# A change to a kernel

A Trainium2 kernel in raw Bass. Each change is traced through the code before it is run; then its result is given, and at the end why.

## The inputs

From the reference program:

~~~python
kernel_name = 'mk_gnn_resnorm_d2_gnn_r32_39ccb6'
~~~

The reference program's inputs, by name, type and shape:

~~~text
x: float32 [50000, 128]
src: int32 [25000]
dst: int32 [25000]
edge_attr_64: float32 [25000, 64]
L0_gnn_Wq: float32 [128, 128]
L0_gnn_bq: float32 [128]
L0_gnn_Wk: float32 [128, 128]
L0_gnn_bk: float32 [128]
L0_gnn_Wv: float32 [128, 128]
L0_gnn_bv: float32 [128]
L0_gnn_Wb: float32 [64, 1]
L0_gnn_bb: float32 [1]
L0_gnn_Wo: float32 [128, 128]
L0_gnn_bo: float32 [128]
L1_gnn_W: float32 [128, 128]
L1_gnn_a: float32 [256, 1]
~~~

## The kernel

This version passes the check below. Parts that the changes do not touch are left out, as marked.

~~~python
import concourse.bass as bass
from concourse import mybir
from contextlib import ExitStack
UNROLL = 4
class Step:
    def __init__(self, off, i=None):
        self.off, self.i = off, i
        self.u, self.w = off % 2, off % 4
        self.g = off if i is None else i * UNROLL + off
    def uses(self, ring):
        count = self.off // ring + 1
        return count if self.i is None else self.i * (UNROLL // ring) + count
    def back(self, k):
        return Step(self.off - k, self.i)
    def runs(self, groups):
        return self.i is not None or 0 <= self.off < groups
# ... lines 17 to 22 stand in the diff
    P = 128
    N, D = x.shape
    NE = src.shape[0]
    ED = edge_attr.shape[1]
    H = 8
    HD = D // H
    G = 4
    TILES = -(-NE // (P * G)) * G
    GROUPS = TILES // G
    EP = P * TILES
    LASTROW = NE - (P - 1) * TILES
    ROWS = (N // P // (GROUPS - 1))
# ... lines 35 to 39 left out
    GW = G * D
# ... lines 41 to 43 left out
    SKIP = 1e5
    SLOPE = 0.2
# ... lines 46 to 52 stand in the diff
        return a.rearrange("(p t) d -> p (t d)", p=P)
    def node_chunk(a, s):
        if s.i is None and s.off == 0:
# ... lines 56 to 59 left out
    with ExitStack() as ctx:
        def sb(name, shape, dt=fp32):
            return ctx.enter_context(nc.sbuf_tensor(name, shape, dt))
        def sem(name):
            return ctx.enter_context(nc.semaphore(name))
        def sems(name, ring):
            return [sem(f"{name}{u}") for u in range(ring)]
        bank = [ctx.enter_context(nc.psum_tensor(f"bank{i}", [P, 512], fp32)) for i in range(8)]
# ... lines 68 to 79 stand in the diff
        v_dst = sb("v_dst", [P, D])
# ... lines 81 to 92 left out
        at_last = sb("at_last", [P, TILES + 2 * G], i32)
        at_last2 = sb("at_last2", [P, TILES + 2 * G], i32)
# ... lines 95 to 99 left out
        edge_in = sb("edge_in", [P, TILES * ED])
# ... lines 101 to 103 left out
        xs = sb("xs", [P, 4, GW])
        xd = sb("xd", [P, 4, GW])
        xsT = sb("xsT", [P, 2, GW])
        xdT = sb("xdT", [P, 2, GW])
        qT = sb("qT", [P, GW])
        prodT = sb("prodT", [P, 2, GW])
# ... lines 110 to 123 left out
        share = sb("share", [P, TILES + G, H])
        ends = sb("ends", [P, 2, H])
# ... lines 126 to 133 stand in the diff
        dot4 = sb("dot4", [P, 4, G])
        yst = sb("yst", [P, G, 6])
# ... lines 136 to 142 left out
        att = sb("att", [P, TILES])
        max_p = sb("max_p", [P, 1])
        max_all = sb("max_all", [1, 1])
# ... lines 146 to 159 stand in the diff
        edges_in = sem("edges_in")
# ... lines 161 to 169 left out
        got_src, got_dst = sems("got_src", 4), sems("got_dst", 4)
# ... lines 171 to 177 stand in the diff
        node_var, node_std, node_ready, node_applied = (
            sem("node_var"), sem("node_std"), sem("node_ready"), sem("node_applied"))
        x1_stored, out_stored = sems("x1_stored", 2), sems("out_stored", 2)
        soft_chain, ends_ready, ends_T = sem("soft_chain"), sem("ends_ready"), sem("ends_T")
# ... lines 182 to 206 stand in the diff
        def wait(eng, s, value):
            if not isinstance(value, int) or value > 0:
                eng.wait_ge(s, value)
        def hold(eng, s, value):
            wait(eng, s, value)
            if not isinstance(value, int):
                eng.sem_inc(held_pool if eng is nc.gpsimd else held_dve, 1)
        def pipeline(eng, body, tail=0):
            for g in range(PEEL):
                body(Step(g))
            with eng.Fori(0, LOOPS, 1) as i:
                for off in range(PEEL, PEEL + UNROLL):
                    body(Step(off, i))
            for g in range(GROUPS, GROUPS + tail):
                body(Step(g))
        class Chain:
            def __init__(self, eng, s, per_step, step=None):
                self.eng, self.sem, self.per, self.k = eng, s, per_step, 0
                self.base = 0 if step is None else step.g * per_step
            def put(self, ins):
                self.k += 1
                assert self.per is None or self.k <= self.per
                ins.then_inc(self.sem, 1)
                return self.k
            def see(self, k):
                hold(self.eng, self.sem, self.base + k)
            def link(self, ins):
                self.see(self.put(ins))
        T = lambda a, u, t: a[:, u, t * D:(t + 1) * D]
        def all_done(eng, sems, each):
            for k, s in enumerate(sems):
                eng.wait_ge(s, 16 * each * ((GROUPS - 1 - k) // len(sems) + 1))
        @block.sync
        def _(sp):
            sp.wait_ge(zeroed, 1)
            sp.dma_start(dst_pad[0:1].rearrange("(a b) -> a b", a=1), sentinel[0:1, 0:1]).then_inc(pad_in, 16)
            sp.dma_start(dst_pad[NE + 1:EP + 2].rearrange("(a b) -> a b", a=1),
                         sentinel[0:1, 1:EP + 2 - NE]).then_inc(pad_in, 16)
# ... lines 245 to 254 left out
            sp.wait_ge(pad_in, 48)
# ... lines 256 to 266 stand in the diff
            sp.dma_start(edge_in[0:head, :], ev).then_inc(attr_in, 16)
            sp.dma_start(edge_in[head:P - 1, :], edge_attr[head * TILES:(P - 1) * TILES, :]
# ... lines 269 to 271 left out
            def stage2(s):
# ... lines 273 to 276 left out
                if b.runs(GROUPS):
                    wait(sp, got_dst[b.w], b.uses(4) * 16 * G)
                    sp.dma_start(edge_view(xd_rows)[:, bass.ds(b.g * GW, GW)], xd[:, b.w, :]).then_inc(xd_stored[b.w], 16)
# ... lines 280 to 285 stand in the diff
                if b.runs(GROUPS):
                    n = chunk_parts(b)
                    wait(sp, node_twice, b.g + 1)
# ... lines 289 to 298 stand in the diff
                    sp.dma_start(edge_view(x1d_rows)[:, bass.ds(b.g * GW, GW)], res[:, b.w, :]).then_inc(x1d_stored[b.w], 16)
# ... lines 300 to 314 stand in the diff
            all_done(sp, out_stored, 1)
            all_done(sp, e_scat, G)
            sp.wait_ge(f_scat, 16)
        @block.gpsimd
        def _(pool):
            pool.memset(sentinel[:, :], N).then_inc(built, 1)
            pool.wait_ge(built, 1)
            pool.memset(sentinel[:, 0:1], -1).then_inc(zeroed, 1)
# ... lines 323 to 336 stand in the diff
            pool.affine_select(out=head_sel[:, :], in_=head_sel[:, :], compare_op=ALU.is_ge, fill=0.0,
                               base=HD - 1, pattern=[[HD, H]], channel_multiplier=-1).then_inc(built, 1)
            def rows(tile, u, t):
                return tile[:, u, t * D:(t + 1) * D]
            def gather(tile, table, idx, u, t, done):
                pool.indirect_dma_start(out=rows(tile, u, t), out_offset=None, in_=table,
                                        in_offset=bass.IndirectOffsetOnAxis(ap=idx, axis=0))\
                    .then_inc(done, 16)
            def scatter(table, tile, idx, u, t, done):
                pool.indirect_dma_start(out=table, out_offset=bass.IndirectOffsetOnAxis(ap=idx, axis=0),
                                        in_=rows(tile, u, t), in_offset=None,
                                        bounds_check=N - 1, oob_is_err=False).then_inc(done, 16)
# ... lines 349 to 358 left out
            def stage4(s):
                hold(pool, c_applied, s.g + 1)
                for t in range(G):
                    scatter(x1_table, res, idx_slot[:, s.w, t:t + 1], s.w, t, c_scat[s.w])
            pipeline(pool, stage4)
            all_done(pool, c_scat, G)
# ... lines 365 to 371 stand in the diff
            gather_c = pool.indirect_dma_start(out=x1c[:, :], out_offset=None, in_=x1_table,
                                               in_offset=bass.IndirectOffsetOnAxis(ap=carry_idx[:, 0:1], axis=0))
            gather_c.then_inc(f_got, 16)
            all_done(pool, out_stored, 1)
            def stage7(s):
                hold(pool, e_applied, s.g + 1)
# ... lines 378 to 384 stand in the diff
        @block.tensor
        def _(pe):
            mm, tr = nc.tensor.matmul, nc.tensor.transpose
            pe.wait_ge(consts_in, 16 * 13)
            pe.wait_ge(built, 4)
            tr(bank[0][:, 0:P], w1[:, :], ident[:, :]).then_inc(w1T_done, 1)
            pe.wait_ge(w1T_sb, 1)
            pe.wait_ge(prep, 1)
# ... lines 393 to 425 stand in the diff
                tr(bank[0][0:H, P:2 * P], ends[:, 1, :], ident[:, :]).then_inc(ends_T, 1)
# ... lines 427 to 460 stand in the diff
            mm(bank[3][:, 0:1], ones[0:1, :], max_all[:, :], start=True, stop=True).then_inc(max_b, 1)
            pe.wait_ge(exp_done, 1)
            mm(bank[4][:, 0:1], ones[:, :], exp_sum[:, :], start=True, stop=True)
# ... lines 464 to 490 stand in the diff
            act.wait_ge(w1T_done, 1)
            fn(w1T[:, :], bank[0][:, 0:P], ACT.Copy).then_inc(w1T_sb, 1)
            def stage2(s):
                b = s.back(1)
                if b.runs(GROUPS):
# ... lines 496 to 498 left out
                    var = nmv[0:n, b.u, :, 1]
# ... lines 500 to 510 stand in the diff
                    fn(qT[:, :], bank[4][:, :], ACT.Identity, bias=bcol[:, 0:1]).then_inc(q_sb, 1)
                    wait(act, node_ready, b.g + 1)
                    wait(act, x1_stored[b.u], b.back(2).uses(2) * 16)
                    wait(act, node_twice, b.g - 1)
                    for r in range(ROWS):
                        cols = slice(r * D, (r + 1) * D)
# ... lines 517 to 522 stand in the diff
                act.wait_ge(args_ready, k + 1)
# ... lines 524 to 569 stand in the diff
            all_done(act, x1d_stored, 1)
            all_done(act, c_scat, G)
            def stage7(s):
                b = s.back(3)
# ... lines 574 to 595 stand in the diff
            fn(total[:, :], y[:, 0, 0:D], ACT.Identity, bias=ysc[:, 0, 1, 0:1], scale=ysc[:, 0, 0, 0:1])\
                .then_inc(f_act, 1)
        @block.vector
        def _(dve):
            v = nc.vector
            chain = Chain(dve, prep_chain, None)
# ... lines 602 to 609 left out
            v.memset(share[:, TILES:, :], 0.0)
            v.memset(carry_row[:, 1, 0:1], 0.0)
            dve.wait_ge(consts_in, 16 * 13)
# ... lines 613 to 618 stand in the diff
            v.tensor_scalar(dst_cl[:, :], cur, float(N - 1), None, ALU.min)
# ... lines 620 to 647 left out
            v.tensor_copy(v_dst[:, :], bank[1][:, D:2 * D]).then_inc(prep, 1)
            def fetch_indices(s, both, ready):
                at = bass.ds((s.g + 2) * G, G)
                w = (s.w + 2) % 4
                last = v.tensor_copy(idx_slot[:, w, 0:G], src_tab[:, at])
                if both:
                    last = v.tensor_copy(idx_slot[:, w, G:2 * G], dst_tab[:, at])
                last.then_inc(ready, 1)
            def stage2(s):
                b, d = s.back(1), s.back(2)
                if b.runs(GROUPS):
                    nb = chunk_parts(b)
                    fin = Chain(dve, node_fin_chain, 1, b)
                    k = nsc[0:nb, b.w, :, :]
# ... lines 662 to 671 stand in the diff
                        .then_inc(node_ready, 1)
                if s.runs(GROUPS):
                    wait(dve, got_src[d.w], d.uses(4) * 16 * G)
                    wait(dve, got_dst[d.w], d.uses(4) * 16 * G)
# ... lines 676 to 680 left out
                    yv = node_in[0:n, s.u, :].rearrange("p (r d) -> p r d", r=ROWS)
                    product = ec.put(v.tensor_tensor(mul, edge_in[:, cols].rearrange("p (t e) -> p t e", t=G),
                                                     wb_row[:, :].unsqueeze(1).to_broadcast([P, G, ED]), ALU.mult))
                    wait(dve, node_loaded[s.u], s.uses(2) * 16)
                    biased = c.put(v.tensor_tensor(yv, yv, bo_row[0:n, :].unsqueeze(1).to_broadcast([n, ROWS, D]),
                                                   ALU.add))
                    ec.see(product)
                    total_e = ec.put(v.tensor_reduce(edge_bias[:, s.w, 0, :], mul, AX, ALU.add))
                    c.see(biased)
# ... lines 690 to 695 stand in the diff
                if d.runs(GROUPS):
                    wait(dve, s_done, d.g + 1)
                    wait(dve, bias_ready, d.g + 1)
                    v.scalar_tensor_tensor(score[:, :, bass.ds(d.g * G, G)],
# ... lines 700 to 702 left out
                                           ALU.mult, ALU.add).then_inc(score_done, 1)
                if s.runs(GROUPS):
                    c.see(stats)
                    for r in range(ROWS):
                        last = v.bn_aggr(nmv[0:n, s.u, r, :], nst[0:n, r, :])
                    last.then_inc(node_var, 1)
                if d.runs(GROUPS):
                    nd = chunk_parts(d)
                    rows = lambda a: a[0:nd, d.u, :].rearrange("p (r d) -> p r d", r=ROWS)
                    wait(dve, node_applied, d.g + 1)
                    wait(dve, out_stored[d.u], d.back(2).uses(2) * 16)
# ... lines 714 to 747 left out
            v.tensor_tensor_scan(carry_row[:, 1, 1:P + 1], factor_row[:, :], bank[0][0:H, 0:P], 0.0,
                                 ALU.mult, ALU.add).then_inc(row_ready, 1)
# ... lines 750 to 754 left out
            v.tensor_tensor(share[:, 0:TILES, :].rearrange("p t h -> p h t"), run_sum[:, :, :], decay[:, :, :],
                            ALU.mult)\
                .then_inc(share_done, 1)
            def invert(b, chain_sem, std_ready, applied):
                c = Chain(dve, chain_sem, 1, b)
                wait(dve, std_ready, b.g + 1)
                wait(dve, applied, b.g - 1)
                c.put(v.reciprocal(ysc[:, b.u, 0, :], ystd[:, b.u, :]))
                return c
            def shift(b, c, stats_done):
# ... lines 765 to 777 stand in the diff
                    last = v.bn_aggr(ymv[:, b.u, t, :], yst[:, t, :])
                return last
            def dot(rows, vector, b, dot_sem):
                for t in range(G):
                    last = v.tensor_tensor_reduce(out=dots[:, t * D:(t + 1) * D], in0=T(rows, b.w, t), in1=vector[:, :],
                                                  scale=1.0, scalar=0.0, op0=ALU.mult, op1=ALU.add,
                                                  accum_out=dot4[:, b.w, t:t + 1])
                last.then_inc(dot_sem, 1)
            def keep_dots(scores, b, dot_sem, done):
# ... lines 787 to 818 stand in the diff
            fetch_indices(Step(-2), False, d_idx)
            fetch_indices(Step(-1), False, d_idx)
            def stage5(s):
                wait(dve, d_got[s.w], s.uses(4) * 16 * G)
                fetch_indices(s, False, d_idx)
                wait(dve, d_chain, s.g)
                dot(xs, v_src, s, d_chain)
                keep_dots(s_src, s, d_chain, d_done)
# ... lines 827 to 829 left out
            dve.wait_ge(d_done, GROUPS)
# ... lines 831 to 837 left out
            v.tensor_scalar(neg_max[:, :], bank[3][:, 0:1], -1.0, None, ALU.mult).then_inc(neg_ready, 1)
# ... lines 839 to 841 left out
            v.tensor_scalar(att[:, :], att[:, :], inv_sum[:, :], None, ALU.mult).then_inc(att_ready, 1)
            def stage7(s):
                a, b, i = s.back(1), s.back(2), s.back(3)
                rec, own = Chain(dve, r_chain, G, s), Chain(dve, own_chain, G, a)
                def running(t):
                    if not s.runs(GROUPS):
                        return
                    if t:
                        rec.see(t)
# ... lines 851 to 857 stand in the diff
                                                   T(xa, s.u, t), ALU.mult, ALU.add))
                def kept(t):
                    if a.runs(GROUPS):
                        wait(dve, own_chain, a.g * G + t)
                        own.put(v.scalar_tensor_tensor(part[:, :], T(agg, a.u, t),
                                                       first_last[:, bass.ds(a.g * G + t, 1)], part[:, :],
# ... lines 864 to 882 stand in the diff
                kept(1)
# ... lines 884 to 893 left out
            dve.wait_ge(f_pe, 1)
            v.tensor_tensor_scan(carryT[:, 1:P + 1], chunkrow[:, :], bank[4][:, 0:P], 0.0, ALU.mult, ALU.add)\
# ... lines 896 to 908 stand in the diff
_INS = ["x", "src", "dst", "edge_attr_64", "L0_gnn_Wq", "L0_gnn_bq", "L0_gnn_Wk", "L0_gnn_bk", "L0_gnn_Wv",
# ... lines 910 to 924 left out
~~~

## The check

Each version is built for the chip and then run in the instruction-level simulator with its race detector on. The run must end, and the outputs must be finite and agree with the reference within bounds. A version can fail by a data race, a semaphore race, a deadlock, NaN or inf, wrong values, a read of memory that it has not written, or a refusal by the build. The simulator fills memory that was never written with NaN and refuses most reads of bytes that still belong to an earlier tile.

## Change 1, to the kernel above

~~~diff
--- before.py
+++ after.py
@@ -17,6 +17,7 @@
 def gnn_kernel(nc, x, src, dst, edge_attr, Wq, bq, Wk, bk, Wv, bv, Wb, bb, Wo, bo, W1, a1, out):
     fp32 = mybir.dt.float32
     i32 = mybir.dt.int32
+    bf16 = mybir.dt.bfloat16
     ALU = mybir.AluOpType
     ACT = mybir.ActivationFunctionType
     AX = mybir.AxisListType.X
@@ -46,7 +47,8 @@
     CH = H * TILES
     xd_rows = nc.dram_tensor("xd_rows", (EP, D), fp32).ap()
     x1d_rows = nc.dram_tensor("x1d_rows", (EP, D), fp32).ap()
-    xs_rows = nc.dram_tensor("xs_rows", (EP, D), fp32).ap()
+    v_rows = nc.dram_tensor("v_rows", (EP, D), fp32).ap()
+    h_rows = nc.dram_tensor("h_rows", (EP, D), fp32).ap()
     x1_table = nc.dram_tensor("x1_table", (N, D), fp32).ap()
     dst_pad = nc.dram_tensor("dst_pad", (EP + 2,), i32)
     def edge_view(a):
@@ -68,12 +70,16 @@
         ident = sb("ident", [P, P])
         ones = sb("ones", [P, P])
         head_sel = sb("head_sel", [P, H])
-        expand = sb("expand", [G * H, G, D])
         wq, wk, wv, wo, w1, w1T = (sb(n, [P, D]) for n in ("wq", "wk", "wv", "wo", "w1", "w1T"))
-        bcol = sb("bcol", [P, 3])
+        bcol = sb("bcol", [P, 2])
         bb_col = sb("bb_col", [P, 1])
         wb_row = sb("wb_row", [P, ED])
-        bo_row = sb("bo_row", [P, D])
+        bias_rows = sb("bias_rows", [P, 2, D])
+        bias_high, bias_mid = sb("bias_high", [P, 2, D], bf16), sb("bias_mid", [P, 2, D], bf16)
+        bias_rest = sb("bias_rest", [P, 2, D])
+        bias_parts = sb("bias_parts", [96, 2, D], bf16)
+        ones_bf = sb("ones_bf", [96, P], bf16)
+        bo_row = bias_rows[:, 1, :]
         a_col = sb("a_col", [P, 2])
         a_wide = sb("a_wide", [P, 2, P])
         v_src = sb("v_src", [P, D])
@@ -126,8 +132,6 @@
         factor_row = sb("factor_row", [H, P])
         carry_row = sb("carry_row", [H, 2, P + 1])
         carry_in = sb("carry_in", [P, H])
-        share_slot = sb("share_slot", [P, 2, G * H])
-        shareT = sb("shareT", [G * H, 2, P])
         y = sb("y", [P, 2, GW])
         res = sb("res", [P, 4, GW])
         dots = sb("dots", [P, GW])
@@ -146,14 +150,14 @@
         neg_max = sb("neg_max", [P, 1])
         exp_sum = sb("exp_sum", [P, 1])
         inv_sum = sb("inv_sum", [P, 1])
-        vT, hT, xa, agg, aggT = (edge_in[:, k * 2 * GW:(k + 1) * 2 * GW].rearrange("p (u w) -> p u w", u=2)
-                                 for k in range(5))
+        hv, hT, xa, agg = (edge_in[:, k * 2 * GW:(k + 1) * 2 * GW].rearrange("p (u w) -> p u w", u=2)
+                           for k in range(4))
+        v_out, v_in, h_out, h_in = y, xs, xd, xs
         part = sb("part", [P, D])
         diag = sb("diag", [P, P])
         chunkrow = sb("chunkrow", [P, P])
         carryT = sb("carryT", [P, P + 1])
         total = sb("total", [P, D])
-        totalT = sb("totalT", [P, D])
         x1c = sb("x1c", [P, D])
         consts_in = sem("consts_in")
         pad_in = sem("pad_in")
@@ -171,7 +175,8 @@
         xT_done, xT_sb = sem("xT_done"), sem("xT_sb")
         qk_done, q_sb = sem("qk_done"), sem("q_sb")
         prod_done, s_done, score_done = sem("prod_done"), sem("s_done"), sem("score_done")
-        xd_stored = sems("xd_stored", 4)
+        xd_stored, v_stored = sems("xd_stored", 4), sems("v_stored", 2)
+        v_mm, v_sb = sem("v_mm"), sem("v_sb")
         node_twice, bias_ready = sem("node_twice"), sem("bias_ready")
         bias_chain, node_chain = sem("bias_chain"), sem("node_chain")
         node_loaded = sems("node_loaded", 2)
@@ -182,25 +187,22 @@
         row_ready, carry_T = sem("row_ready"), sem("carry_T")
         args_ready, exps_done = sem("args_ready"), sem("exps_done")
         share_done = sem("share_done")
-        xd_back = sems("xd_back", 4)
-        share_cp = sem("share_cp")
-        vx_T, vx_Tsb, shT_sb = sem("vx_T"), sem("vx_Tsb"), sem("shT_sb")
-        v_mm, v_sb, x_mm, h_done, o_mm = sem("v_mm"), sem("v_sb"), sem("x_mm"), sem("h_done"), sem("o_mm")
+        xd_back, v_back = sems("xd_back", 4), sems("v_back", 4)
+        hv_done, hv_T, hv_Tsb, o_mm = sem("hv_done"), sem("hv_T"), sem("hv_Tsb"), sem("o_mm")
         c_var, c_std, c_fin_chain, node_fin_chain = sem("c_var"), sem("c_std"), sem("c_fin_chain"), sem("node_fin_chain")
         e_var, e_std, e_fin_chain = sem("e_var"), sem("e_std"), sem("e_fin_chain")
         c_chain, c_stats, c_applied, sd_chain, sd_done = (
             sem("c_chain"), sem("c_stats"), sem("c_applied"), sem("sd_chain"), sem("sd_done"))
         c_y = sem("c_y")
         c_scat, x1d_stored = sems("c_scat", 4), sems("x1d_stored", 4)
-        d_idx, d_got, d_chain, d_done, xs_stored = sem("d_idx"), sems("d_got", 4), sem("d_chain"), sem("d_done"), sems("xs_stored", 4)
+        d_idx, d_got, d_chain, d_done = sem("d_idx"), sems("d_got", 4), sem("d_chain"), sem("d_done")
+        d_T, d_Tsb, h_mm, h_sb, h_stored = sem("d_T"), sem("d_Tsb"), sem("h_mm"), sem("h_sb"), sems("h_stored", 4)
         att_chain, max_col, max_T, max_one, max_b = (
             sem("att_chain"), sem("max_col"), sem("max_T"), sem("max_one"), sem("max_b"))
         neg_ready, exp_done, sum_b, att_ready = sem("neg_ready"), sem("exp_done"), sem("sum_b"), sem("att_ready")
-        xs_back, x1d_back = sems("xs_back", 4), sems("x1d_back", 4)
+        h_back, x1d_back = sems("h_back", 4), sems("x1d_back", 4)
         xa_done, r_chain, own_chain = sem("xa_done"), sem("r_chain"), sem("own_chain")
-        e_T, e_Tsb, e_mm, e_chain, e_stats, e_applied = (
-            sem("e_T"), sem("e_Tsb"), sem("e_mm"), sem("e_chain"), sem("e_stats"), sem("e_applied"))
-        e_y = sem("e_y")
+        e_y, e_chain, e_stats, e_applied = sem("e_y"), sem("e_chain"), sem("e_stats"), sem("e_applied")
         e_scat = sems("e_scat", 4)
         f_dve, f_pe, f_act, f_got, f_scat = sem("f_dve"), sem("f_pe"), sem("f_act"), sem("f_got"), sem("f_scat")
         block = ctx.enter_context(nc.Block())
@@ -256,11 +258,13 @@
             sp.dma_start(dst_raw[:, :], bass.AP(dst_pad, 0, [[TILES, P], [1, TILES + 2]])).then_inc(edges_in, 16)
             for tile, w in ((wq, Wq), (wk, Wk), (wv, Wv), (wo, Wo), (w1, W1)):
                 sp.dma_start(tile[:, :], w).then_inc(consts_in, 16)
-            for c, b in enumerate((bq, bk, bv)):
+            for c, b in enumerate((bq, bk)):
                 sp.dma_start(bcol[:, c:c + 1], b.rearrange("(p a) -> p a", a=1)).then_inc(consts_in, 16)
             sp.dma_start(bb_col[:, :], bb.rearrange("(p a) -> p a", a=1).to_broadcast([P, 1])).then_inc(consts_in, 16)
             sp.dma_start(wb_row[:, :], Wb.rearrange("e a -> a e").to_broadcast([P, ED])).then_inc(consts_in, 16)
-            sp.dma_start(bo_row[:, :], bo.rearrange("(a d) -> a d", a=1).to_broadcast([P, D])).then_inc(consts_in, 16)
+            for c, b in enumerate((bv, bo)):
+                sp.dma_start(bias_rows[:, c, :], b.rearrange("(a d) -> a d", a=1).to_broadcast([P, D]))\
+                    .then_inc(consts_in, 16)
             for c in range(2):
                 sp.dma_start(a_col[:, c:c + 1], a1[c * D:(c + 1) * D, :]).then_inc(consts_in, 16)
             ev = edge_attr[0:head * TILES, :].rearrange("(p t) e -> p (t e)", p=head)
@@ -280,6 +284,8 @@
                 b = s.back(2)
                 if b.runs(GROUPS):
                     n = chunk_parts(b)
+                    wait(sp, v_sb, b.g + 1)
+                    sp.dma_start(edge_view(v_rows)[:, bass.ds(b.g * GW, GW)], v_out[:, b.u, :]).then_inc(v_stored[b.u], 16)
                     wait(sp, node_applied, b.g + 1)
                     sp.dma_start(node_chunk(x1_table, b), node_x1[0:n, b.u, :]).then_inc(x1_stored[b.u], 16)
                 b = s.back(3)
@@ -289,10 +295,13 @@
                     sp.dma_start(node_chunk(out, b), node_out[0:n, b.u, :]).then_inc(out_stored[b.u], 16)
             pipeline(sp, stage2, 3)
             all_done(sp, xd_stored, 1)
+            all_done(sp, v_stored, 1)
             def stage4(s):
                 if s.runs(GROUPS):
                     wait(sp, c_y, s.g - 3)
                     sp.dma_start(xd[:, s.w, :], edge_view(xd_rows)[:, bass.ds(s.g * GW, GW)]).then_inc(xd_back[s.w], 16)
+                    wait(sp, hv_done, s.g - 3)
+                    sp.dma_start(v_in[:, s.w, :], edge_view(v_rows)[:, bass.ds(s.g * GW, GW)]).then_inc(v_back[s.w], 16)
                 b = s.back(5)
                 if b.runs(GROUPS):
                     wait(sp, c_applied, b.g + 1)
@@ -300,15 +309,17 @@
             sp.wait_ge(score_done, GROUPS)
             pipeline(sp, stage4, 5)
             def stage5(s):
-                wait(sp, d_got[s.w], s.uses(4) * 16 * G)
-                sp.dma_start(edge_view(xs_rows)[:, bass.ds(s.g * GW, GW)], xs[:, s.w, :]).then_inc(xs_stored[s.w], 16)
-            pipeline(sp, stage5)
-            all_done(sp, xs_stored, 1)
+                b = s.back(2)
+                if b.runs(GROUPS):
+                    wait(sp, h_sb, b.g + 1)
+                    sp.dma_start(edge_view(h_rows)[:, bass.ds(b.g * GW, GW)], h_out[:, b.w, :]).then_inc(h_stored[b.w], 16)
+            pipeline(sp, stage5, 2)
+            all_done(sp, h_stored, 1)
             all_done(sp, x1d_stored, 1)
             sp.wait_ge(d_done, GROUPS)
             def stage7(s):
                 wait(sp, xa_done, s.g - 3)
-                sp.dma_start(xs[:, s.w, :], edge_view(xs_rows)[:, bass.ds(s.g * GW, GW)]).then_inc(xs_back[s.w], 16)
+                sp.dma_start(h_in[:, s.w, :], edge_view(h_rows)[:, bass.ds(s.g * GW, GW)]).then_inc(h_back[s.w], 16)
                 wait(sp, e_y, s.g - 3)
                 sp.dma_start(xd[:, s.w, :], edge_view(x1d_rows)[:, bass.ds(s.g * GW, GW)]).then_inc(x1d_back[s.w], 16)
             pipeline(sp, stage7)
@@ -323,14 +334,10 @@
             pool.memset(src_tab[:, :], 0)
             pool.memset(edge_in[:, LASTROW * ED:TILES * ED], 0.0).then_inc(zeroed, 1)
             pool.memset(ident[:, :], 0.0)
-            pool.memset(expand[:, :, :], 0.0)
             pool.memset(head_sel[:, :], 1.0).then_inc(built, 1)
             pool.wait_ge(built, 2)
             pool.affine_select(out=ident[:, :], in_=ident[:, :], compare_op=ALU.not_equal, fill=1.0,
                                base=0, pattern=[[-1, P]], channel_multiplier=1)
-            ex = expand[:, :, :].rearrange("q t (h c) -> q t h c", h=H)
-            pool.affine_select(out=ex, in_=ex, compare_op=ALU.not_equal, fill=1.0,
-                               base=0, pattern=[[-H, G], [-1, H], [0, HD]], channel_multiplier=1)
             pool.affine_select(out=head_sel[:, :], in_=head_sel[:, :], compare_op=ALU.is_ge, fill=0.0,
                                base=0, pattern=[[-HD, H]], channel_multiplier=1).then_inc(built, 1)
             pool.wait_ge(built, 3)
@@ -365,7 +372,7 @@
             def stage5(s):
                 hold(pool, d_idx, s.g + 1)
                 hold(pool, d_done, s.g - 3)
-                hold(pool, xs_stored[s.w], s.back(4).uses(4) * 16)
+                hold(pool, d_T, s.g - 3)
                 for t in range(G):
                     gather(xs, x1_table, idx_slot[:, s.w, t:t + 1], s.w, t, d_got[s.w])
             pipeline(pool, stage5)
@@ -378,7 +385,7 @@
                 for t in range(G):
                     scatter(out, res, idx_slot[:, s.w, t:t + 1], s.w, t, e_scat[s.w])
             pipeline(pool, stage7)
-            pool.wait_ge(f_act, 3)
+            pool.wait_ge(f_act, 2)
             pool.indirect_dma_start(out=out, out_offset=bass.IndirectOffsetOnAxis(ap=carry_idx[:, 1:2], axis=0),
                                     in_=total[:, :], in_offset=None,
                                     bounds_check=N - 1, oob_is_err=False).then_inc(f_scat, 16)
@@ -393,33 +400,42 @@
             for c in range(2):
                 last = mm(bank[1][:, c * D:(c + 1) * D], a_wide[:, c, :], w1T[:, :], start=True, stop=True)
             last.then_inc(v_done, 1)
+            def add_bias(to, k):
+                mm(to[:, :], ones_bf[:, :], bias_parts[:, k, :].unsqueeze(1).to_broadcast([96, G, D]),
+                   start=True, stop=False)
             def stage2(s):
-                if s.runs(GROUPS):
-                    wait(pe, got_src[s.w], s.uses(4) * 16 * G)
-                    wait(pe, got_dst[s.w], s.uses(4) * 16 * G)
-                    wait(pe, xT_sb, s.g * 2)
+                d, b = s.back(2), s.back(1)
+                if d.runs(GROUPS):
+                    wait(pe, prod_done, d.g + 1)
+                    wait(pe, score_done, d.g - 1)
                     for t in range(G):
-                        tr(bank[2][:, t * P:(t + 1) * P], T(xs, s.w, t), ident[:, :])
-                    for t in range(G):
-                        last = tr(bank[3][:, t * P:(t + 1) * P], T(xd, s.w, t), ident[:, :])
-                    last.then_inc(xT_done, 1)
-                b = s.back(1)
+                        last = mm(bank[6 + d.u][:, t * H:(t + 1) * H], prodT[:, d.u, t * P:(t + 1) * P],
+                                  head_sel[:, :], start=True, stop=True)
+                    last.then_inc(s_done, 1)
                 if b.runs(GROUPS):
                     wait(pe, xT_sb, b.g * 2 + 2)
                     wait(pe, q_sb, b.g)
                     wait(pe, prod_done, b.g)
                     mm(bank[4][:, :], wq[:, :], xsT[:, b.u, :], start=True, stop=True)
                     mm(bank[5][:, :], wk[:, :], xdT[:, b.u, :], start=True, stop=True).then_inc(qk_done, 1)
-                b = s.back(2)
-                if b.runs(GROUPS):
-                    wait(pe, prod_done, b.g + 1)
-                    wait(pe, score_done, b.g - 1)
+                    wait(pe, v_sb, b.g - 1)
+                    add_bias(bank[b.u], 0)
                     for t in range(G):
-                        last = mm(bank[6 + b.u][:, t * H:(t + 1) * H], prodT[:, b.u, t * P:(t + 1) * P],
-                                  head_sel[:, :], start=True, stop=True)
-                    last.then_inc(s_done, 1)
+                        last = mm(bank[b.u][:, t * D:(t + 1) * D], T(xdT, b.u, t), wv[:, :], start=False,
+                                  stop=t == G - 1)
+                    last.then_inc(v_mm, 1)
+                if s.runs(GROUPS):
+                    wait(pe, xT_sb, s.g * 2)
+                    wait(pe, got_src[s.w], s.uses(4) * 16 * G)
+                    for t in range(G):
+                        tr(bank[2][:, t * P:(t + 1) * P], T(xs, s.w, t), ident[:, :])
+                    wait(pe, got_dst[s.w], s.uses(4) * 16 * G)
+                    for t in range(G):
+                        last = tr(bank[3][:, t * P:(t + 1) * P], T(xd, s.w, t), ident[:, :])
+                    last.then_inc(xT_done, 1)
             pe.wait_ge(prep, 2)
             pipeline(pe, stage2, 2)
+            pe.wait_ge(v_sb, GROUPS)
             for k in range(2):
                 pe.wait_ge(ends_ready, k + 1)
                 tr(bank[0][0:H, 0:P], ends[:, 0, :], ident[:, :])
@@ -427,34 +443,38 @@
                 pe.wait_ge(row_ready, k + 1)
                 tr(bank[1][:, 0:H], carry_row[:, k, 0:P], ident[0:H, 0:H]).then_inc(carry_T, 1)
             def stage4(s):
-                if s.runs(GROUPS):
-                    wait(pe, xd_back[s.w], s.uses(4) * 16)
-                    wait(pe, vx_Tsb, s.g)
+                b = s.back(1)
+                if b.runs(GROUPS):
+                    wait(pe, hv_Tsb, b.g + 1)
+                    wait(pe, c_y, b.g - 1)
+                    add_bias(bank[b.u], 1)
                     for t in range(G):
-                        tr(bank[2][:, t * P:(t + 1) * P], T(xd, s.w, t), ident[:, :])
-                    wait(pe, shT_sb, s.g)
-                    wait(pe, share_cp, s.g + 1)
-                    tr(bank[3][0:G * H, 0:P], share_slot[:, s.u, :], ident[:, :]).then_inc(vx_T, 1)
+                        last = mm(bank[b.u][:, t * D:(t + 1) * D], T(hT, b.u, t), wo[:, :], start=False,
+                                  stop=t == G - 1)
+                    last.then_inc(o_mm, 1)
+                if s.runs(GROUPS):
+                    wait(pe, hv_done, s.g + 1)
+                    wait(pe, hv_Tsb, s.g - 1)
+                    for t in range(G):
+                        last = tr(bank[2 + s.u][:, t * P:(t + 1) * P], T(hv, s.u, t), ident[:, :])
+                    last.then_inc(hv_T, 1)
+            pe.wait_ge(share_done, 1)
+            pipeline(pe, stage4, 1)
+            def stage5(s):
                 b = s.back(1)
                 if b.runs(GROUPS):
-                    wait(pe, vx_Tsb, b.g + 1)
-                    wait(pe, v_sb, b.g - 1)
-                    mm(bank[4 + b.u][:, :], wv[:, :], xdT[:, b.u, :], start=True, stop=True).then_inc(v_mm, 1)
-                    wait(pe, shT_sb, b.g + 1)
-                    wait(pe, h_done, b.g - 1)
+                    wait(pe, d_Tsb, b.g + 1)
+                    wait(pe, h_sb, b.g - 1)
                     for t in range(G):
-                        last = mm(bank[6 + b.u][:, t * P:(t + 1) * P], expand[:, t, :], shareT[:, b.u, :],
-                                  start=True, stop=True)
-                    last.then_inc(x_mm, 1)
-                b = s.back(2)
-                if b.runs(GROUPS):
-                    wait(pe, h_done, b.g + 1)
-                    wait(pe, c_y, b.g - 1)
+                        last = mm(bank[4 + b.u][:, t * D:(t + 1) * D], T(xsT, b.u, t), w1[:, :], start=True, stop=True)
+                    last.then_inc(h_mm, 1)
+                if s.runs(GROUPS):
+                    wait(pe, d_got[s.w], s.uses(4) * 16 * G)
+                    wait(pe, d_Tsb, s.g - 1)
                     for t in range(G):
-                        last = mm(bank[b.u][:, t * D:(t + 1) * D], T(hT, b.u, t), wo[:, :], start=True, stop=True)
-                    last.then_inc(o_mm, 1)
-            pe.wait_ge(share_done, 1)
-            pipeline(pe, stage4, 2)
+                        last = tr(bank[6 + s.u][:, t * P:(t + 1) * P], T(xs, s.w, t), ident[:, :])
+                    last.then_inc(d_T, 1)
+            pipeline(pe, stage5, 1)
             pe.wait_ge(max_col, 1)
             tr(bank[2][0:1, 0:P], max_p[:, :], ident[:, :]).then_inc(max_T, 1)
             pe.wait_ge(max_one, 1)
@@ -464,27 +484,15 @@
             mm(bank[5][:, 0:P], ones[:, :], diag[:, :], start=True, stop=True).then_inc(sum_b, 1)
             pe.wait_ge(att_ready, 1)
             def stage7(s):
-                b = s.back(1)
-                if b.runs(GROUPS):
-                    wait(pe, e_Tsb, b.g + 1)
-                    wait(pe, e_y, b.g - 1)
-                    for t in range(G):
-                        last = mm(bank[b.u][:, t * D:(t + 1) * D], T(aggT, b.u, t), w1[:, :], start=True, stop=True)
-                    last.then_inc(e_mm, 1)
-                if s.runs(GROUPS):
-                    wait(pe, r_chain, (s.g + 1) * G)
-                    wait(pe, e_Tsb, s.g - 1)
-                    for t in range(G):
-                        last = tr(bank[2 + s.u][:, t * P:(t + 1) * P], T(agg, s.u, t), ident[:, :])
-                    last.then_inc(e_T, 1)
-            pipeline(pe, stage7, 1)
+                wait(pe, x1d_back[s.w], s.uses(4) * 16)
+                wait(pe, e_applied, s.g - 3)
+                mm(bank[s.w][:, :], ident[:, :], xd[:, s.w, :], start=True, stop=False)
+                wait(pe, r_chain, (s.g + 1) * G)
+                mm(bank[s.w][:, :], ident[:, :], agg[:, s.u, :], start=False, stop=True).then_inc(e_y, 1)
+            pipeline(pe, stage7)
             tr(bank[4][:, 0:P], T(agg, (GROUPS - 1) % 2, G - 1), ident[:, :]).then_inc(f_pe, 1)
             pe.wait_ge(f_dve, 1)
             tr(bank[5][:, 0:P], carryT[:, 0:P], ident[:, :]).then_inc(f_pe, 1)
-            pe.wait_ge(f_dve, 2)
-            tr(bank[6][:, 0:P], total[:, :], ident[:, :]).then_inc(f_pe, 1)
-            pe.wait_ge(f_act, 1)
-            mm(bank[7][:, 0:D], totalT[:, :], w1[:, :], start=True, stop=True).then_inc(f_pe, 1)
         @block.scalar
         def _(act):
             fn = nc.scalar.activation
@@ -500,11 +508,6 @@
                     fn(nstd[0:n, b.u, 0, :], var, ACT.Sqrt, bias=eps_cols[0:n, 0:1])
                     fn(nstd[0:n, b.u, 1, :], var, ACT.Sqrt, bias=eps_cols[0:n, 1:2], scale=1.0 + EPS)\
                         .then_inc(node_std, 1)
-                if s.runs(GROUPS):
-                    wait(act, xT_done, s.g + 1)
-                    wait(act, qk_done, s.g - 1)
-                    fn(xsT[:, s.u, :], bank[2][:, :], ACT.Copy).then_inc(xT_sb, 1)
-                    fn(xdT[:, s.u, :], bank[3][:, :], ACT.Copy).then_inc(xT_sb, 1)
                 if b.runs(GROUPS):
                     wait(act, qk_done, b.g + 1)
                     wait(act, prod_done, b.g)
@@ -517,6 +520,14 @@
                         last = fn(node_x1[0:n, b.u, cols], node_in[0:n, b.u, cols], ACT.Identity,
                                   bias=nsc[0:n, b.w, 2, r:r + 1], scale=nsc[0:n, b.w, 0, r:r + 1])
                     last.then_inc(node_applied, 1)
+                    wait(act, v_mm, b.g + 1)
+                    wait(act, v_stored[b.u], b.back(2).uses(2) * 16)
+                    fn(v_out[:, b.u, :], bank[b.u][:, :], ACT.Copy).then_inc(v_sb, 1)
+                if s.runs(GROUPS):
+                    wait(act, xT_done, s.g + 1)
+                    wait(act, v_mm, s.g - 1)
+                    fn(xsT[:, s.u, :], bank[2][:, :], ACT.Copy).then_inc(xT_sb, 1)
+                    fn(xdT[:, s.u, :], bank[3][:, :], ACT.Copy).then_inc(xT_sb, 1)
             act.wait_ge(consts_in, 16 * 13)
             pipeline(act, stage2, 1)
             for k in range(3):
@@ -524,46 +535,44 @@
                 e = (weight, decay, tmp)[k]
                 fn(e[:, :, :], e[:, :, :], ACT.Exp).then_inc(exps_done, 1)
             act.wait_ge(share_done, 1)
-            def apply(b, stats, done, at, first_free):
+            def apply(b, rows, stats, done, at, first_free):
                 wait(act, stats, b.g + 1)
                 first_free()
                 fn(idx_slot[:, b.w, 0:G], at[:, bass.ds(b.g * G, G)], ACT.Copy)
                 for t in range(G):
-                    last = fn(T(res, b.w, t), T(y, b.u, t), ACT.Identity,
+                    last = fn(T(res, b.w, t), rows[:, t * D:(t + 1) * D], ACT.Identity,
                               bias=ysc[:, b.u, 1, t:t + 1], scale=ysc[:, b.u, 0, t:t + 1])
                 last.then_inc(done, 1)
             def deviation(b, var_ready, std_ready, stats):
                 wait(act, var_ready, b.g + 1)
                 wait(act, stats, b.g - 1)
                 fn(ystd[:, b.u, :], ymv[:, b.u, :, 1], ACT.Sqrt, bias=eps_cols[:, 0:1]).then_inc(std_ready, 1)
-            def copy_shares(off, step):
-                u = (step.off + off) % 2
-                fn(share_slot[:, u, :].rearrange("p (t h) -> p t h", t=G), share[:, bass.ds((step.g + off) * G, G), :],
-                   ACT.Copy).then_inc(share_cp, 1)
-            copy_shares(0, Step(0))
             def stage4(s):
-                b = s.back(3)
+                b, a = s.back(3), s.back(1)
                 if b.runs(GROUPS):
                     deviation(b, c_var, c_std, c_stats)
-                if s.runs(GROUPS):
-                    wait(act, vx_T, s.g + 1)
-                    wait(act, v_mm, s.g - 1)
-                    fn(xdT[:, s.u, :], bank[2][:, :], ACT.Copy).then_inc(vx_Tsb, 1)
-                    copy_shares(1, s)
-                    wait(act, x_mm, s.g - 1)
-                    fn(shareT[:, s.u, :], bank[3][0:G * H, 0:P], ACT.Copy).then_inc(shT_sb, 1)
-                a = s.back(1)
                 if a.runs(GROUPS):
-                    wait(act, v_mm, a.g + 1)
-                    wait(act, h_done, a.g - 1)
-                    fn(vT[:, a.u, :], bank[4 + a.u][:, :], ACT.Identity, bias=bcol[:, 2:3]).then_inc(v_sb, 1)
+                    wait(act, hv_T, a.g + 1)
+                    wait(act, o_mm, a.g - 1)
+                    fn(hT[:, a.u, :], bank[2 + a.u][:, :], ACT.Copy).then_inc(hv_Tsb, 1)
                 if b.runs(GROUPS):
                     def free():
                         wait(act, sd_done, b.g - 3)
                         wait(act, x1d_stored[b.w], b.back(4).uses(4) * 16)
                         wait(act, c_scat[b.w], b.back(4).uses(4) * 16 * G)
-                    apply(b, c_stats, c_applied, at_last, free)
+                    apply(b, y[:, b.u, :], c_stats, c_applied, at_last, free)
             pipeline(act, stage4, 3)
+            def stage5(s):
+                b = s.back(1)
+                if s.runs(GROUPS):
+                    wait(act, d_T, s.g + 1)
+                    wait(act, h_mm, s.g - 1)
+                    fn(xsT[:, s.u, :], bank[6 + s.u][:, :], ACT.Copy).then_inc(d_Tsb, 1)
+                if b.runs(GROUPS):
+                    wait(act, h_mm, b.g + 1)
+                    wait(act, h_stored[b.w], b.back(4).uses(4) * 16)
+                    fn(h_out[:, b.w, :], bank[4 + b.u][:, :], ACT.Copy).then_inc(h_sb, 1)
+            pipeline(act, stage5, 1)
             act.wait_ge(neg_ready, 1)
             fn(att[:, :], logit[:, :], ACT.Exp, bias=neg_max[:, :], accum_out=exp_sum[:, :]).then_inc(exp_done, 1)
             act.wait_ge(att_ready, 1)
@@ -574,22 +583,15 @@
                 if b.runs(GROUPS):
                     deviation(b, e_var, e_std, e_stats)
                 if s.runs(GROUPS):
-                    wait(act, xs_back[s.w], s.uses(4) * 16)
+                    wait(act, h_back[s.w], s.uses(4) * 16)
                     wait(act, r_chain, (s.g - 1) * G)
                     for t in range(G):
-                        last = fn(T(xa, s.u, t), T(xs, s.w, t), ACT.Copy, scale=att[:, bass.ds(s.g * G + t, 1)])
+                        last = fn(T(xa, s.u, t), T(h_in, s.w, t), ACT.Copy, scale=att[:, bass.ds(s.g * G + t, 1)])
                     last.then_inc(xa_done, 1)
-                a = s.back(1)
-                if a.runs(GROUPS):
-                    wait(act, e_T, a.g + 1)
-                    wait(act, e_mm, a.g - 1)
-                    fn(aggT[:, a.u, :], bank[2 + a.u][:, :], ACT.Copy).then_inc(e_Tsb, 1)
-                if b.runs(GROUPS):
-                    apply(b, e_stats, e_applied, at_last2,
+                if b.runs(GROUPS):
+                    apply(b, bank[b.w], e_stats, e_applied, at_last2,
                           lambda: wait(act, e_scat[b.w], b.back(4).uses(4) * 16 * G))
             pipeline(act, stage7, 3)
-            act.wait_ge(f_pe, 3)
-            fn(totalT[:, :], bank[6][:, 0:P], ACT.Copy).then_inc(f_act, 1)
             act.wait_ge(f_dve, 3)
             fn(ystd[:, 0, 0:1], ymv[:, 0, 0, 1:2], ACT.Sqrt, bias=eps_cols[:, 0:1]).then_inc(f_act, 1)
             act.wait_ge(f_dve, 4)
@@ -613,6 +615,14 @@
             for c in range(2):
                 last = v.tensor_copy(a_wide[:, c, :], a_col[:, c:c + 1].to_broadcast([P, P]))
             last.then_inc(prep, 1)
+            v.memset(bias_parts[:, :, :], 0.0)
+            v.memset(ones_bf[:, :], 1.0)
+            chain.link(v.tensor_copy(bias_high[:, :, :], bias_rows[:, :, :]))
+            v.tensor_copy(bias_parts[0:1, :, :], bias_high[0:1, :, :])
+            chain.link(v.tensor_tensor(bias_rest[:, :, :], bias_rows[:, :, :], bias_high[:, :, :], ALU.subtract))
+            chain.link(v.tensor_copy(bias_mid[:, :, :], bias_rest[:, :, :]))
+            v.tensor_copy(bias_parts[32:33, :, :], bias_mid[32:33, :, :])
+            v.tensor_tensor(bias_parts[64:65, :, :], bias_rest[64:65, :, :], bias_mid[64:65, :, :], ALU.subtract)
             dve.wait_ge(edges_in, 16)
             chain.link(v.tensor_copy(dst_f[:, :], dst_raw[:, :]))
             cur, prv, nxt = dst_f[:, 1:TILES + 1], dst_f[:, 0:TILES], dst_f[:, 2:TILES + 2]
@@ -662,10 +672,6 @@
                     wait(dve, node_std, b.g + 1)
                     wait(dve, node_twice, b.g - 3)
                     inverse = fin.put(v.reciprocal(k[:, 0:2], nstd[0:nb, b.u, :, :]))
-                    wait(dve, q_sb, b.g + 1)
-                    wait(dve, s_done, b.g - 1)
-                    v.scalar_tensor_tensor(prodT[:, b.u, :], bank[5][:, :], bcol[:, 1:2], qT[:, :],
-                                           ALU.add, ALU.mult).then_inc(prod_done, 1)
                     fin.see(inverse)
                     v.tensor_tensor(k[:, 3], nstd[0:nb, b.u, 0, :], k[:, 1], ALU.mult)
                     v.scalar_tensor_tensor(k[:, 2], nmv[0:nb, b.u, :, 0], -1.0, k[:, 0], ALU.mult, ALU.mult)\
@@ -690,6 +696,12 @@
                     for r in range(ROWS):
                         last = v.bn_stats(nst[0:n, r, :], node_in[0:n, s.u, r * D:(r + 1) * D])
                     stats = c.put(last)
+                if b.runs(GROUPS):
+                    wait(dve, q_sb, b.g + 1)
+                    wait(dve, s_done, b.g - 1)
+                    v.scalar_tensor_tensor(prodT[:, b.u, :], bank[5][:, :], bcol[:, 1:2], qT[:, :],
+                                           ALU.add, ALU.mult).then_inc(prod_done, 1)
+                if s.runs(GROUPS):
                     ec.see(total_e)
                     v.tensor_scalar(edge_bias[:, s.w, 1, :], edge_bias[:, s.w, 0, :], bb_col[:, :], None, ALU.add)\
                         .then_inc(bias_ready, 1)
@@ -765,13 +777,9 @@
                 c.see(1)
                 v.scalar_tensor_tensor(ysc[:, b.u, 1, :], ymv[:, b.u, :, 0], -1.0, ysc[:, b.u, 0, :],
                                        ALU.mult, ALU.mult).then_inc(stats_done, 1)
-            def residual(b, o_ready, y_done, applied):
-                wait(dve, o_ready, b.g + 1)
-                wait(dve, applied, b.g - 1)
-                v.tensor_tensor(y[:, b.u, :], xd[:, b.w, :], bank[b.u][:, :], ALU.add).then_inc(y_done, 1)
-            def moments(b, tiles):
+            def moments(b, rows, tiles):
                 for t in tiles:
-                    last = v.bn_stats(yst[:, t, :], T(y, b.u, t))
+                    last = v.bn_stats(yst[:, t, :], rows[:, t * D:(t + 1) * D])
                 return last
             def combine(b, tiles):
                 for t in tiles:
@@ -787,32 +795,35 @@
                 wait(dve, dot_sem, b.g + 1)
                 v.tensor_copy(scores[:, bass.ds(b.g * G, G)], dot4[:, b.w, :]).then_inc(done, 1)
             def stage4(s):
-                a, b, i, d = s.back(1), s.back(2), s.back(3), s.back(4)
+                b, i, d = s.back(2), s.back(3), s.back(4)
+                if s.runs(GROUPS):
+                    wait(dve, v_back[s.w], s.uses(4) * 16)
+                    wait(dve, hv_T, s.g - 1)
+                    v.tensor_tensor(hv[:, s.u, :].rearrange("p (q c) -> p q c", c=HD),
+                                    v_in[:, s.w, :].rearrange("p (q c) -> p q c", c=HD),
+                                    share[:, bass.ds(s.g * G, G), :].rearrange("p t h -> p (t h)").unsqueeze(2)
+                                    .to_broadcast([P, G * H, HD]), ALU.mult).then_inc(hv_done, 1)
                 if i.runs(GROUPS):
                     inverse = invert(i, c_fin_chain, c_std, c_applied)
-                if a.runs(GROUPS):
-                    wait(dve, v_sb, a.g + 1)
-                    wait(dve, x_mm, a.g + 1)
-                    wait(dve, o_mm, a.g - 1)
-                    v.tensor_tensor(hT[:, a.u, :], vT[:, a.u, :], bank[6 + a.u][:, :], ALU.mult).then_inc(h_done, 1)
+                if b.runs(GROUPS):
+                    wait(dve, o_mm, b.g + 1)
+                    wait(dve, xd_back[b.w], b.uses(4) * 16)
+                    wait(dve, c_applied, b.g - 1)
+                    v.tensor_tensor(y[:, b.u, :], xd[:, b.w, :], bank[b.u][:, :], ALU.add).then_inc(c_y, 1)
                 if i.runs(GROUPS):
                     shift(i, inverse, c_stats)
-                if b.runs(GROUPS):
-                    residual(b, o_mm, c_y, c_applied)
                 if d.runs(GROUPS):
                     wait(dve, c_applied, d.g + 1)
                     wait(dve, sd_chain, d.g)
                     dot(res, v_dst, d, sd_chain)
                 if b.runs(GROUPS):
-                    c = Chain(dve, c_chain, 2, b)
-                    yv = y[:, b.u, :].rearrange("p (t d) -> p t d", t=G)
+                    c = Chain(dve, c_chain, 1, b)
                     wait(dve, c_y, b.g + 1)
-                    biased = c.put(v.tensor_tensor(yv, yv, bo_row[:, :].unsqueeze(1).to_broadcast([P, G, D]), ALU.add))
+                    stats = c.put(moments(b, y[:, b.u, :], range(G)))
                 if d.runs(GROUPS):
                     keep_dots(s_dst, d, sd_chain, sd_done)
                 if b.runs(GROUPS):
-                    c.see(biased)
-                    c.link(moments(b, range(G)))
+                    c.see(stats)
                     combine(b, range(G)).then_inc(c_var, 1)
             pipeline(dve, stage4, 4)
             all_done(dve, c_scat, G)
@@ -851,7 +862,7 @@
                         prev = T(agg, s.u, t - 1)
                     else:
                         wait(dve, xa_done, s.g + 1)
-                        wait(dve, e_T, s.g - 1)
+                        wait(dve, e_y, s.g - 1)
                         wait(dve, r_chain, s.g * G)
                         prev = T(agg, 1 - s.u, G - 1)
                     rec.put(v.scalar_tensor_tensor(T(agg, s.u, t), prev, same_prev[:, bass.ds(s.g * G + t, 1)],
@@ -864,19 +875,16 @@
                                                        ALU.mult, ALU.add))
                 if i.runs(GROUPS):
                     inverse = invert(i, e_fin_chain, e_std, e_applied)
-                if b.runs(GROUPS):
-                    wait(dve, x1d_back[b.w], b.uses(4) * 16)
-                    residual(b, e_mm, e_y, e_applied)
+                running(0)
                 if i.runs(GROUPS):
                     shift(i, inverse, e_stats)
-                running(0)
                 if b.runs(GROUPS):
                     wait(dve, e_y, b.g + 1)
-                    moments(b, (0, 1))
+                    moments(b, bank[b.w], (0, 1))
                 running(1)
                 if b.runs(GROUPS):
                     c = Chain(dve, e_chain, 1, b)
-                    c.put(moments(b, (2, 3)))
+                    c.put(moments(b, bank[b.w], (2, 3)))
                 running(2)
                 kept(0)
                 running(3)
@@ -896,13 +904,13 @@
                 .then_inc(f_dve, 1)
             dve.wait_ge(f_pe, 2)
             v.tensor_tensor(total[:, :], part[:, :], bank[5][:, 0:P], ALU.add).then_inc(f_dve, 1)
-            dve.wait_ge(f_pe, 4)
+            dve.wait_ge(f_dve, 2)
             dve.wait_ge(f_got, 16)
             dve.wait_ge(e_applied, GROUPS)
-            c.link(v.tensor_tensor(y[:, 0, 0:D], x1c[:, :], bank[7][:, 0:D], ALU.add))
+            c.link(v.tensor_tensor(y[:, 0, 0:D], x1c[:, :], total[:, :], ALU.add))
             c.link(v.bn_stats(yst[:, 0, :], y[:, 0, 0:D]))
             v.bn_aggr(ymv[:, 0, 0, :], yst[:, 0, :]).then_inc(f_dve, 1)
-            dve.wait_ge(f_act, 2)
+            dve.wait_ge(f_act, 1)
             c.link(v.reciprocal(ysc[:, 0, 0, 0:1], ystd[:, 0, 0:1]))
             v.scalar_tensor_tensor(ysc[:, 0, 1, 0:1], ymv[:, 0, 0, 0:1], -1.0, ysc[:, 0, 0, 0:1], ALU.mult, ALU.mult)\
                 .then_inc(f_dve, 1)
~~~

### Trace

1. The diff, hunk by hunk.
- Names: `bf16`; `v_rows`, `h_rows` replace `xs_rows`; `expand`, `share_slot`, `shareT`, `totalT` go. `bias_rows`, three bf16/fp32 split tiles, `bias_parts` and `ones_bf` come.
- Aliases: `hv, hT, xa, agg` over `edge_in`; `v_out=y`, `v_in=xs`, `h_out=xd`, `h_in=xs`.
- Semaphores: `v_stored`, `v_back`, `hv_done`, `hv_T`, `hv_Tsb`, `d_T`, `d_Tsb`, `h_mm`, `h_sb`, `h_stored`, `h_back`; `share_cp` and others go.
- SP: constants, `v_rows` store and reload, `h_rows` store and reload.
- Pool: `expand` selects go; stage5 waits `d_T`; final wait is `f_act` 2.
- PE: stage2 reordered with a V product in banks 0/1; stage4 transposes `hv` (banks 2/3); new stage5 (banks 4-7); stage7 accumulates in banks 0-3; tail shortened.
- ACT: stage2 reordered, `copy_shares` removed, `hT` and stage5 copies added.
- DVE: bias split, `prodT` moved, stage4 multiplies `v_in` by `share`, stage7 reads PSUM, new tail.

2. Constants. The loads number 5 + 2 + 1 + 1 + 2 + 2 = 13, so `16 * 13` still holds. Index 0 is bv and index 1 is bo, matching `add_bias(..., 0)` in stage2 and `add_bias(..., 1)` in stage4.

3. Bias split. Is `bias_parts` complete before PE reads it? Its writes precede the `v_dst` copy, which raises `prep` to 2, and PE has `pe.wait_ge(prep, 2)`. Within DVE, `bias_high`, `bias_rest` and `bias_mid` each sit behind a `chain.link`. Rows 0, 32 and 64 hold the three parts; the other rows are zero, and `ones_bf` is all ones over K = 96. The sum gives back the fp32 bias to about 24 bits. The bf16 matmul has `start=True` over the whole bank and the following four have `start=False`, so they add onto it.

4. Stage2 banks 0/1. Group 0 writes bank 0, last read by ACT for `w1T` (PE waited `w1T_sb`); group 1 writes bank 1, last read for `v_dst`, covered by `prep`. Group 2 waits `v_sb` >= 1. Before the carry transposes into bank 0 stands `pe.wait_ge(v_sb, GROUPS)`.

5. Could the stage2 reorder deadlock? At step s, PE needs `prod_done` for s-2 (DVE step s-1) and `xT_sb` 2(s-1)+2 (end of ACT step s-1). ACT's `qk_done` needs only that. DVE's moved `q_sb` wait needs ACT step s, whose earlier part needs `node_var` of s-1 from DVE step s-1. `node_ready` comes from DVE earlier in step s. `xdT` overwrite at step s waits `v_mm` >= s-1, meaning group s-2, which PE issued at step s-1. No cycle appears among the printed waits.

6. `y` as `v_out`. ACT at group b waits `v_stored` for b-2. SP stores group b after `v_sb`. In stage4 DVE overwrites `y` after `xd_back`, whose DMA was issued after `all_done(sp, v_stored, 1)`. Ordered.

7. Stage4 on DVE, group 0. The lines are `wait(dve, v_back[s.w], s.uses(4) * 16)`, giving `v_back0 >= 16`; `wait(dve, hv_T, s.g - 1)`, value -1, which emits nothing; then a multiply that reads `share[:, bass.ds(s.g * G, G), :]`, that is `share[:, 0:4, :]`. Who writes those bytes? DVE itself: `v.tensor_tensor(share[:, 0:TILES, :]..., run_sum, decay, ALU.mult)` with `.then_inc(share_done, 1)`. After that line the printed code goes straight to `def invert`, and only definitions stand before `pipeline(dve, stage4, 4)`. So the `share` write and its first read are neighbouring DVE instructions.

8. Is there an order between them? `share_done` is waited by `pe.wait_ge(share_done, 1)` and `act.wait_ge(share_done, 1)`, and by no printed DVE line. Could `v_back0` carry it? SP issues that DMA after `score_done` reaches GROUPS and after `all_done` on `xd_stored` and `v_stored`; for group 0 its `c_y` and `hv_done` waits are -3 and drop out. All of that lies before the softmax scans that yield `share`. So `v_back0` can reach 16 well before `share` lands. The `i`, `b` and `d` branches do not run at Step(0), so no other wait intervenes.

9. Does one queue suffice? The Trainium skill's VectorE page states that the DRAIN emitted after every DVE op does not make a same-engine read-after-write safe, with stale tails measured. The kernel treats it so elsewhere: `wait(dve, c_y, b.g + 1)` on its own sum, `c.see(stats)`, and the new `dve.wait_ge(f_dve, 2)` before reading `total`. The old path read `share` on ACT behind `act.wait_ge(share_done, 1)`; removing `copy_shares` moved the reader to DVE and left the wait behind on ACT. This is an unordered write and read of SBUF, met on every schedule.

10. Does a later group close it? Group 2 waits `hv_T` >= 1, which PE raises only after its own `share_done` wait, so groups from 2 on are ordered. Groups 0 and 1 are not.

11. Remaining stage4. `hv[u]` reuse waits `hv_T` s-1, `hT[u]` waits `o_mm` a-1, banks 2/3 wait `hv_Tsb`, banks 0/1 wait `c_y`. Each covers the group two back.

12. Stage5. `xs` refill waits `d_done` and `d_T` of s-4; `xd` as `h_out` begins after ACT has seen every `c_stats`, hence every `c_y`. `h_rows` is reread only after `all_done(sp, h_stored, 1)`. `xsT` waits `h_mm` of s-2.

13. Stage7. Bank s.w is rewritten after `e_applied` of s-4; DVE and ACT read it in turn through `e_stats`. `agg` is refilled after `e_y` of s-2. In the tail, `f_act` now counts 1 then 2, and `f_pe` 1 then 2, matching the waits.

14. Weighing. Banks, aliases and counts close on printed lines. The one open place is the `share` read of groups 0 and 1, which no semaphore separates from the `share` write. The race detector should report this read-after-write before any value is compared. Forecast: a data race on `share`.

Verdict before the run: it fails with a data race (chance of passing: 10 in 100).

### Result

The version failed with a data race.

~~~text
RaceCondition: Single-core race (core 0)
READ(share) without proper synchronization with prior op WRITE(share) which is DVE instruction #1444, but this READ is only synchronized with DVE instructions through #1443.
Prior Instruction I-4449 : DVE TensorTensor wait:S[soft_chain]>=12 out=[dt.float32@share_set:[[1600, 128], [1, 8], [8, 196]]] in=[dt.float32@run_sum_set:[[1568, 128], [1, 1568]], dt.float32@decay_set:[[1568, 128], [1, 1568]]] op=AluOpType.mult  update:S[share_done]++1
Current Instruction I-4451 : DVE TensorTensor wait:S[v_back0]>=16 out=[dt.float32@edge_in_set:[[12544, 128], [1, 512]]] in=[dt.float32@xs_set:[[2048, 128], [1, 512]], dt.float32@share_set:[[1600, 128], [1, 32], [0, 16]]] op=AluOpType.mult  update:S[hv_done]++1
~~~

## Trying a fix

Steps 7 to 9 found this fault: DVE instruction #1444, I-4449, writes `share` and raises `share_done`; I-4451 reads it waiting only for `v_back0` >= 16, so DVE is known finished only through #1443. One DVE wait on `share_done` before the stage4 pipeline covers groups 0 and 1.

~~~diff
--- before.py
+++ after.py
@@ -826,4 +826,5 @@
                     c.see(stats)
                     combine(b, range(G)).then_inc(c_var, 1)
+            dve.wait_ge(share_done, 1)
             pipeline(dve, stage4, 4)
             all_done(dve, c_scat, G)
~~~

The new wait stands after the `share` write in DVE's own order and before every stage4 read, so the reported pair is ordered; `share_done` is raised once by that write, so the wait cannot block. It adds no increment and no space. The risk left is a second fault in the stages behind, stage5 and stage7 aliases or the bf16 bias sums, which the first stop could have hidden. Chance of passing: 77 in 100.

The patched version passed the check.

The pass confirms that one DVE wait on `share_done` cures the fault and that nothing behind it breaks the check; the patched version was not run on a chip. It adds no more order than the first read needs and takes back no part of the change. The overlap given up is at most that of group 0's multiply with the `share` write. The same wait could stand inside stage4, just before the multiply that reads `share`.

## Why change 1 failed

The rule that decides the case is that issue order on VectorE does not make a read after a write safe; it comes from the Trainium skill's VectorE page.

Chip harm is unclear: that page measured a stale tail of about 32 bf16 columns. Here the latest element read by group 0 is number 7·196 + 3 = 1375 of 0 to 1567, so 192 elements follow it.

The trace in hindsight. The forecast of the trace was right, and steps 7 to 9 decided it. The failing run reports group 0 only, so it does not test what step 10 says of group 1. The patched version adds one wait on `share_done` and passes, so the closings in steps 11 to 13 raise no complaint from the simulator. The same holds for step 6: `y` is reused in stage4 with no DVE wait on `v_stored`, and is ordered through SP and the reloads that it issues after that wait, `xd_back` and `v_back`.

To carry over. When a change moves a reader of a buffer from another engine onto the engine that writes it, check that a wait or an explicit drain now orders the reader after the write, such as a wait on the write's semaphore, or on one that is raised only after a wait for it, as `hv_T` does from group 2 on; issue order on VectorE does not order a read after a write.
